# Diagonal of the query–key pair matrix moved from fp32 PE matmuls to a Pool product, a two-part f32r split and ones-matmuls, with pair-keeping reordered

A Trainium2 kernel in raw Bass, reviewed for correctness before it was run.

## The reference

~~~python
import numpy as np
import jax
import jax.numpy as jnp
def _softmax(x, axis=-1):
    return jax.nn.softmax(x, axis=axis)
def _gelu(x):
    return jax.nn.gelu(x, approximate=True)
def _silu(x):
    return jax.nn.silu(x)
def _sigmoid(x):
    return jax.nn.sigmoid(x)
def _layernorm(x, axis=-1, eps=1e-05):
    m = jnp.mean(x, axis=axis, keepdims=True)
    v = jnp.var(x, axis=axis, keepdims=True)
    return (x - m) / jnp.sqrt(v + eps)
def _scatter_add(tgt, idx, src, axis=0):
    return tgt.at[idx].add(src)
def _segment_sum(src, seg, n):
    return jax.ops.segment_sum(src, seg, n)
kernel_name = 'mk_seq_preln_d1_jaxref_r4_15a2a5'
def setup_inputs(seed: int=0):
    np.random.seed(seed)
    _w = jnp.asarray
    def _L0_attn_setup():
        import jax, jax.numpy as jnp
        import numpy as np
        H, DK, DV, GG = (16, 128, 128, 16)
        NG = DK // GG
        SCALE = DK ** (-0.5)
        EPS = 1e-05
        def _short_conv(x, w):
            K = w.shape[1]
            xp = jnp.pad(x, ((0, 0), (K - 1, 0), (0, 0)))
            y = jax.lax.conv_general_dilated(xp, jnp.transpose(w)[:, None, :], (1,), 'VALID', dimension_numbers=('NWC', 'WIO', 'NWC'), feature_group_count=w.shape[0])
            return jax.nn.silu(y)
        def _l2norm(x, eps=1e-06):
            return x * jax.lax.rsqrt(jnp.sum(x * x, -1, keepdims=True) + eps)
        def _forward(hidden_states, Wq, Wk, Wv, conv_q, conv_k, conv_v, Wf1, Wf2, Wb, A_log, dt_bias, Wg, bg, norm_w, Wo):
            B, T, D = hidden_states.shape
            q = _short_conv(hidden_states @ Wq, conv_q).reshape(B, T, H, DK)
            k = _short_conv(hidden_states @ Wk, conv_k).reshape(B, T, H, DK)
            v = _short_conv(hidden_states @ Wv, conv_v).reshape(B, T, H, DV)
            q = _l2norm(q) * SCALE
            k = _l2norm(k)
            g_grouped = (hidden_states @ Wf1 @ Wf2).reshape(B, T, H, NG)
            g_eff = -jnp.exp(A_log)[:, None] * jax.nn.softplus(g_grouped + dt_bias.reshape(H, NG))
            g_eff = jnp.repeat(g_eff, GG, axis=-1)
            beta = jax.nn.sigmoid(hidden_states @ Wb)
            def step(S, inp):
                qt, kt, vt, gt, bt = inp
                S = S * jnp.exp(gt)[..., None]
                err = jnp.einsum('bhk,bhkv->bhv', kt, S)
                delta = bt[..., None] * (vt - err)
                S = S + kt[..., None] * delta[:, :, None, :]
                ot = jnp.einsum('bhk,bhkv->bhv', qt, S)
                return (S, ot)
            tm = lambda x: jnp.moveaxis(x, 1, 0)
            S0 = jnp.zeros((B, H, DK, DV), hidden_states.dtype)
            _, o = jax.lax.scan(step, S0, (tm(q), tm(k), tm(v), tm(g_eff), tm(beta)))
            o = jnp.moveaxis(o, 0, 1)
            gate = (hidden_states @ Wg + bg).reshape(B, T, H, DV)
            y = o * jax.nn.silu(gate)
            y = y * jax.lax.rsqrt(jnp.mean(y * y, -1, keepdims=True) + EPS) * norm_w
            return y.reshape(B, T, H * DV) @ Wo
        key = jax.random.key(seed)
        ks = jax.random.split(key, 16)
        B, T, D = (2, 256, 512)
        KD, VD = (H * DK, H * DV)
        init = lambda k, sh: jax.random.normal(k, sh, jnp.float32) * 0.02
        return {'hidden_states': jax.random.normal(ks[0], (B, T, D), jnp.float32), 'Wq': init(ks[1], (D, KD)), 'Wk': init(ks[2], (D, KD)), 'Wv': init(ks[3], (D, VD)), 'conv_q': init(ks[4], (KD, 4)), 'conv_k': init(ks[5], (KD, 4)), 'conv_v': init(ks[6], (VD, 4)), 'Wf1': init(ks[7], (D, DV)), 'Wf2': init(ks[8], (DV, H * NG)), 'Wb': init(ks[9], (D, H)), 'A_log': jnp.log(jax.random.uniform(ks[10], (H,), jnp.float32, 1.0, 16.0)), 'dt_bias': jnp.zeros((H * NG,), jnp.float32), 'Wg': init(ks[11], (D, VD)), 'bg': jnp.zeros((VD,), jnp.float32), 'norm_w': jnp.ones((DV,), jnp.float32), 'Wo': init(ks[12], (VD, D))}
    _L0_attn_in = _L0_attn_setup()
    def _L0_ffn_setup():
        import jax, jax.numpy as jnp
        import numpy as np
        D_MODEL = 512
        D_FF = 352
        N_EXPERTS = 6
        TOP_K = 2
        B, S = (8, 1024)
        key = jax.random.key(seed)
        ks = jax.random.split(key, 6)
        x = jax.random.normal(ks[0], (B, S, D_MODEL), dtype=jnp.float32)
        W1 = jax.random.normal(ks[1], (N_EXPERTS, D_MODEL, D_FF), dtype=jnp.float32) * 0.02
        b1 = jax.random.normal(ks[2], (N_EXPERTS, D_FF), dtype=jnp.float32) * 0.02
        W2 = jax.random.normal(ks[3], (N_EXPERTS, D_FF, D_MODEL), dtype=jnp.float32) * 0.02
        b2 = jax.random.normal(ks[4], (N_EXPERTS, D_MODEL), dtype=jnp.float32) * 0.02
        gate_W = jax.random.normal(ks[5], (N_EXPERTS, D_MODEL), dtype=jnp.float32) * 0.02
        return {'x': x, 'gate_W': gate_W, 'W1': W1, 'b1': b1, 'W2': W2, 'b2': b2}
    _L0_ffn_in = _L0_ffn_setup()
    _d = {'L0_attn_hidden_states': _L0_attn_in['hidden_states'], 'L0_attn_Wq': _L0_attn_in['Wq'], 'L0_attn_Wk': _L0_attn_in['Wk'], 'L0_attn_Wv': _L0_attn_in['Wv'], 'L0_attn_conv_q': _L0_attn_in['conv_q'], 'L0_attn_conv_k': _L0_attn_in['conv_k'], 'L0_attn_conv_v': _L0_attn_in['conv_v'], 'L0_attn_Wf1': _L0_attn_in['Wf1'], 'L0_attn_Wf2': _L0_attn_in['Wf2'], 'L0_attn_Wb': _L0_attn_in['Wb'], 'L0_attn_A_log': _L0_attn_in['A_log'], 'L0_attn_dt_bias': _L0_attn_in['dt_bias'], 'L0_attn_Wg': _L0_attn_in['Wg'], 'L0_attn_bg': _L0_attn_in['bg'], 'L0_attn_norm_w': _L0_attn_in['norm_w'], 'L0_attn_Wo': _L0_attn_in['Wo'], 'L0_ffn_gate_W': _L0_ffn_in['gate_W'], 'L0_ffn_W1': _L0_ffn_in['W1'], 'L0_ffn_b1': _L0_ffn_in['b1'], 'L0_ffn_W2': _L0_ffn_in['W2'], 'L0_ffn_b2': _L0_ffn_in['b2']}
    _x0 = _d['L0_attn_hidden_states']
    _d['L0_attn_hidden_states'] = jax.random.normal(jax.random.fold_in(jax.random.key(seed), 1), (4, 1024, 512), dtype=_x0.dtype)
    del _x0
    return _d
def reference(L0_attn_hidden_states, L0_attn_Wq, L0_attn_Wk, L0_attn_Wv, L0_attn_conv_q, L0_attn_conv_k, L0_attn_conv_v, L0_attn_Wf1, L0_attn_Wf2, L0_attn_Wb, L0_attn_A_log, L0_attn_dt_bias, L0_attn_Wg, L0_attn_bg, L0_attn_norm_w, L0_attn_Wo, L0_ffn_gate_W, L0_ffn_W1, L0_ffn_b1, L0_ffn_W2, L0_ffn_b2):
    def _L0_attn_ref(hidden_states, Wq, Wk, Wv, conv_q, conv_k, conv_v, Wf1, Wf2, Wb, A_log, dt_bias, Wg, bg, norm_w, Wo):
        import jax, jax.numpy as jnp
        import numpy as np
        H, DK, DV, GG = (16, 128, 128, 16)
        NG = DK // GG
        SCALE = DK ** (-0.5)
        EPS = 1e-05
        def _short_conv(x, w):
            K = w.shape[1]
            xp = jnp.pad(x, ((0, 0), (K - 1, 0), (0, 0)))
            y = jax.lax.conv_general_dilated(xp, jnp.transpose(w)[:, None, :], (1,), 'VALID', dimension_numbers=('NWC', 'WIO', 'NWC'), feature_group_count=w.shape[0])
            return jax.nn.silu(y)
        def _l2norm(x, eps=1e-06):
            return x * jax.lax.rsqrt(jnp.sum(x * x, -1, keepdims=True) + eps)
        def _forward(hidden_states, Wq, Wk, Wv, conv_q, conv_k, conv_v, Wf1, Wf2, Wb, A_log, dt_bias, Wg, bg, norm_w, Wo):
            B, T, D = hidden_states.shape
            q = _short_conv(hidden_states @ Wq, conv_q).reshape(B, T, H, DK)
            k = _short_conv(hidden_states @ Wk, conv_k).reshape(B, T, H, DK)
            v = _short_conv(hidden_states @ Wv, conv_v).reshape(B, T, H, DV)
            q = _l2norm(q) * SCALE
            k = _l2norm(k)
            g_grouped = (hidden_states @ Wf1 @ Wf2).reshape(B, T, H, NG)
            g_eff = -jnp.exp(A_log)[:, None] * jax.nn.softplus(g_grouped + dt_bias.reshape(H, NG))
            g_eff = jnp.repeat(g_eff, GG, axis=-1)
            beta = jax.nn.sigmoid(hidden_states @ Wb)
            def step(S, inp):
                qt, kt, vt, gt, bt = inp
                S = S * jnp.exp(gt)[..., None]
                err = jnp.einsum('bhk,bhkv->bhv', kt, S)
                delta = bt[..., None] * (vt - err)
                S = S + kt[..., None] * delta[:, :, None, :]
                ot = jnp.einsum('bhk,bhkv->bhv', qt, S)
                return (S, ot)
            tm = lambda x: jnp.moveaxis(x, 1, 0)
            S0 = jnp.zeros((B, H, DK, DV), hidden_states.dtype)
            _, o = jax.lax.scan(step, S0, (tm(q), tm(k), tm(v), tm(g_eff), tm(beta)))
            o = jnp.moveaxis(o, 0, 1)
            gate = (hidden_states @ Wg + bg).reshape(B, T, H, DV)
            y = o * jax.nn.silu(gate)
            y = y * jax.lax.rsqrt(jnp.mean(y * y, -1, keepdims=True) + EPS) * norm_w
            return y.reshape(B, T, H * DV) @ Wo
        return _forward(hidden_states, Wq, Wk, Wv, conv_q, conv_k, conv_v, Wf1, Wf2, Wb, A_log, dt_bias, Wg, bg, norm_w, Wo)
    def _L0_ffn_ref(x, gate_W, W1, b1, W2, b2):
        import jax, jax.numpy as jnp
        import numpy as np
        D_MODEL = 512
        D_FF = 352
        N_EXPERTS = 6
        TOP_K = 2
        B, S = (8, 1024)
        gate_logits = jnp.einsum('bd,ed->be', x.mean(axis=1), gate_W)
        gate_probs = jax.nn.softmax(gate_logits, axis=-1)
        topk_vals, topk_idx = jax.lax.top_k(gate_probs, TOP_K)
        topk_vals = topk_vals / topk_vals.sum(axis=-1, keepdims=True)
        W1g = W1[topk_idx]
        b1g = b1[topk_idx]
        W2g = W2[topk_idx]
        b2g = b2[topk_idx]
        h = jnp.einsum('bsd,bkdf->bksf', x, W1g) + b1g[:, :, None, :]
        h = jax.nn.gelu(h, approximate=False)
        eo = jnp.einsum('bksf,bkfd->bksd', h, W2g) + b2g[:, :, None, :]
        return jnp.einsum('bk,bksd->bsd', topk_vals, eo)
    x = L0_attn_hidden_states
    x = x + _L0_attn_ref(_layernorm(x, axis=-1), L0_attn_Wq, L0_attn_Wk, L0_attn_Wv, L0_attn_conv_q, L0_attn_conv_k, L0_attn_conv_v, L0_attn_Wf1, L0_attn_Wf2, L0_attn_Wb, L0_attn_A_log, L0_attn_dt_bias, L0_attn_Wg, L0_attn_bg, L0_attn_norm_w, L0_attn_Wo)
    x = x + _L0_ffn_ref(_layernorm(x, axis=-1), L0_ffn_gate_W, L0_ffn_W1, L0_ffn_b1, L0_ffn_W2, L0_ffn_b2)
    return x
_drawn_inputs = setup_inputs
def setup_inputs(seed=0):
    import zlib
    import numpy as np
    out = dict(_drawn_inputs(seed))
    spreads = {'L0_attn_dt_bias': (0.0, 0.8), 'L0_attn_bg': (0.0, 0.8), 'L0_attn_norm_w': (1.0, 0.6)}
    factors = {'L0_attn_Wq': 8.0,
     'L0_attn_Wk': 8.0,
     'L0_attn_Wv': 8.0,
     'L0_attn_conv_q': 8.0,
     'L0_attn_conv_k': 8.0,
     'L0_attn_conv_v': 8.0,
     'L0_attn_Wf1': 8.0,
     'L0_attn_Wf2': 8.0,
     'L0_attn_Wb': 8.0,
     'L0_attn_A_log': 8.0,
     'L0_attn_Wg': 8.0,
     'L0_attn_Wo': 8.0,
     'L0_ffn_b1': 64.0,
     'L0_ffn_b2': 28.308,
     'L0_ffn_gate_W': 4.872,
     'L0_ffn_W1': 6.223,
     'L0_ffn_W2': 5.695}
    for name, (base, spread) in spreads.items():
        noise = np.random.default_rng([zlib.crc32(name.encode()), seed]).standard_normal(out[name].shape)
        drawn = base * np.exp(spread * noise) if base else spread * noise
        out[name] = jnp.asarray(drawn.astype(out[name].dtype))
    for name, factor in factors.items():
        out[name] = (out[name] * factor).astype(out[name].dtype)
    return out
~~~

## The kernel before

This version passed the check below.

Parts that the change does not touch are left out, as marked.

~~~python
from contextlib import ExitStack
import concourse.bass as bass
from concourse import mybir
P = 128
F32 = mybir.dt.float32
F32R = mybir.dt.float32r
I32 = mybir.dt.int32
U32 = mybir.dt.uint32
ALU = mybir.AluOpType
ACT = mybir.ActivationFunctionType
AX_X = mybir.AxisListType.X
class Step:
    def __init__(self, odd, z=None, par_z=None, z_first=False, a=None, par_a=None, m=None, par_m=None, jm=None,
                 m_first=False, b=None, par_b=None, jb=None, c=None, ends=False, e=None, he=None, je=None):
        self.odd = odd
        self.z, self.par_z, self.z_first = z, par_z, z_first
        self.a, self.par_a = a, par_a
        self.m, self.par_m, self.jm, self.m_first = m, par_m, jm, m_first
        self.b, self.par_b, self.jb = b, par_b, jb
        self.c, self.ends = c, ends
        self.e, self.he, self.je = e, he, je
class Signal:
    def __init__(self, sem, per):
        self.sem, self.per = sem, per
    def at(self, unit, k):
        return unit * self.per + k
def wait_apart(eng, sem, value, passed):
    eng.wait_ge(sem, value)
    eng.sem_inc(passed, 1)
def preln_delta_moe(nc, x, Wq, Wk, Wv, conv_q, conv_k, conv_v, Wf1, Wf2, Wb, A_log, dt_bias, Wg, bg,
                    norm_w, Wo, gate_W, W1, b1, W2, b2, out):
    B, T, D = x.shape
    H = A_log.shape[0]
    HC = Wq.shape[1]
    NG = Wf2.shape[1] // H
    GG = P // NG
    KC = D // P
    J = T // P
    UC = B * P
    TAPS = conv_q.shape[1]
    HALO = TAPS - 1
    LEVELS = 7
    SCALE = float(P) ** -0.5
    L2_EPS, LN_EPS = 1e-6, 1e-5
    E, _, FF = W1.shape
    FCH = [(0, 128), (128, 128), (256, FF - 256)]
    NF = len(FCH)
    assert HC == H * P and UC == 512 and H * NG == P and H % 2 == 0 and J % 2 == 0 and J > 2 and 256 < FF <= 384
    GRAIN = 2.0 ** 46
    assert 1 << LEVELS == P
    PRODUCTS = [(2 * UC - (2 * UC >> l), UC >> l) for l in range(LEVELS + 1)]
    PC = PRODUCTS[-1][0] + PRODUCTS[-1][1]
    y_scratch = nc.dram_tensor("y_scratch", [J, B, P, H, P], F32, kind="Internal").ap()
    beta_scratch = nc.dram_tensor("beta_scratch", [H, J, UC], F32, kind="Internal").ap()
    decay_scratch = nc.dram_tensor("decay_scratch", [H, NG, J, PC], F32, kind="Internal").ap()
    with ExitStack() as whole:
        bank = [whole.enter_context(nc.psum_tensor(f"bank{i}", [P, 512], F32)) for i in range(8)]
        ident = whole.enter_context(nc.sbuf_tensor("ident", [P, P], F32))
        ones = whole.enter_context(nc.sbuf_tensor("ones", [P, P], F32))
        ln_eps = whole.enter_context(nc.sbuf_tensor("ln_eps", [P, 1], F32))
# ... lines 61 to 64 left out
def attention(nc, ctx, env):
# ... lines 66 to 73 left out
    def sb(name, shape, dt=F32):
        return ctx.enter_context(nc.sbuf_tensor(name, shape, dt))
    def sem(name):
        return ctx.enter_context(nc.semaphore(name))
# ... lines 78 to 88 left out
    ZI = sb("ZI", [P, LEVELS - 1, UC], F32R)
# ... lines 90 to 94 left out
    HEAD_LOADS = 8
    head_loaded = sem("head_loaded")
    def load_head(sp, h, par):
# ... lines 98 to 101 left out
        for m, c in enumerate((conv_q, conv_k, conv_v)):
            sp.dma_start(taps[par][:, m, :], c[at, :]).then_inc(head_loaded, 16)
        sp.dma_start(bg_col[par][:], bg.rearrange("(c o) -> c o", o=1)[at, :]).then_inc(head_loaded, 16)
    with ExitStack() as c0:
        def sb0(name, shape, dt=F32):
            return c0.enter_context(nc.sbuf_tensor(name, shape, dt))
        def sem0(name):
            return c0.enter_context(nc.semaphore(name))
# ... lines 110 to 154 left out
        NCONST = 5 + NG
        ATANH = [2.0 / n for n in range(1, 16, 2)]
        SP_STEPS = 4 + len(ATANH)
# ... lines 158 to 189 left out
        @block.gpsimd
        def _(pool):
            nc.gpsimd.memset(ident[:], 0.0).then_inc(pool_steps, 1)
            pool.wait_ge(pool_steps, 1)
            nc.gpsimd.affine_select(out=ident[:], in_=ident[:], compare_op=ALU.not_equal, fill=1.0, base=0,
                                    pattern=[[-1, P]], channel_multiplier=1).then_inc(pool_steps, 1)
# ... lines 196 to 198 left out
            nc.gpsimd.memset(l2_eps[:], L2_EPS)
            nc.gpsimd.memset(level_mask[:], GRAIN).then_inc(pool_steps, 1)
            nc.gpsimd.memset(all_pairs[:, 1], 0.0)
            nc.gpsimd.memset(state[:], 0.0)
            pool.wait_ge(pool_steps, 3)
            nc.gpsimd.tensor_copy(ident_r[:], ident[:])
            nc.gpsimd.tensor_copy(ones_r[:], ones[:])
# ... lines 206 to 212 left out
            for l in range(LEVELS):
                half, blocks = 1 << l, P >> (l + 1)
                m = level_mask[:, l, :].rearrange("p (b m s) -> p b m s", b=B, m=blocks)
                nc.gpsimd.affine_select(out=m, in_=m, compare_op=ALU.is_ge, fill=0.0, base=0,
                                        pattern=[[0, B], [-2 * half, blocks], [0, half]],
                                        channel_multiplier=1).then_inc(pool_steps, 1)
                pool.wait_ge(pool_steps, 4 + 2 * l)
                nc.gpsimd.affine_select(out=m, in_=m, compare_op=ALU.is_ge, fill=0.0, base=half - 1,
                                        pattern=[[0, B], [2 * half, blocks], [0, half]],
                                        channel_multiplier=-1).then_inc(pool_steps, 1)
            with pool.Fori(0, J) as j:
                pool.wait_ge(decay_ready, j + 1)
                for l in range(LEVELS):
                    if l > 0:
                        pool.wait_ge(products_ready, j * LEVELS + l)
                    (at, n), (to, _) = PRODUCTS[l:l + 2]
                    pair = decay[:, at:at + n].rearrange("p (m two) -> p m two", two=2)
# ... lines 230 to 282 left out
        def _(act):
# ... lines 284 to 293 left out
            def chunk(j, first):
                for k in range(KC):
                    act.wait_ge(x_transposed, j * KC + (k + 1))
                    nc.scalar.activation(xT[:, k, bass.ds(j * UC, UC)], bank[k][:], ACT.Copy).then_inc(xT_ready, 1)
                act.wait_ge(beta_logits_done, j + 1)
                if not first:
                    act.wait_ge(beta_steps, j * 2 - 1)
                nc.scalar.activation(b_exp[:], bank[5][0:H, :], ACT.Exp, scale=-1.0).then_inc(beta_exp_ready, 1)
                act.wait_ge(f1_done, j + 1)
                nc.scalar.activation(f1_sb[:], bank[4][:], ACT.Copy).then_inc(f1_ready, 1)
                if not first:
                    decays(j - 1)
# ... lines 306 to 325 left out
        def _(pe):
            pe.wait_ge(pool_steps, 2)
            pe.wait_ge(consts_loaded, 16 * NCONST)
            with pe.Fori(0, J // 2) as jj:
                for p in range(2):
# ... lines 331 to 346 left out
                    pe.wait_ge(f1_ready, j + 1)
                    nc.tensor.matmul(bank[6][:], wf2[:], f1_sb[:], start=True, stop=True).then_inc(f2_done, 1)
    pre = sb("pre", [P, 3, B, HALO + P])
    conv = sb("conv", [P, 3, B, P])
    silu = sb("silu", [P, 2, UC])
    v_u = sb("v_u", [P, UC])
    gate = sb("gate", [P, UC])
    squares = sb("squares", [P, 2, UC], F32R)
    squares_rest = sb("squares_rest", [P, 2, UC], F32R)
    rnorm = sb("rnorm", [P, 2, UC])
    decay_u = [sb(f"decay_u{p}", [P, PC]) for p in range(2)]
    beta_u = sb("beta_u", [P, UC])
    q_hat, k_hat = silu[:, 0], silu[:, 1]
    KQ = sb("KQ", [P, 2, UC])
    KQ_scan = sb("KQ_scan", [P, 2, UC])
    KR = sb("KR", [P, UC])
    X = [sb(f"X{p}", [P, UC], F32R) for p in range(2)]
# ... lines 364 to 372 left out
    y_sq = sb("y_sq", [P, UC])
    y_rn = sb("y_rn", [P, UC])
    y_out = y_rn
    REFINEMENTS = 2
    dve_waits_passed, pool_waits_passed = sem("dve_waits_passed"), sem("pool_waits_passed")
    unit_loaded = signal("unit_loaded", 32)
    y_stored = sem("y_stored")
    qk_projected = signal("qk_projected", 2)
    v_projected = signal("v_projected", 1)
    gate_projected = signal("gate_projected", 1)
    sums_done = signal("sums_done", 2)
    diag_done = signal("diag_done", 1)
    level_done = signal("level_done", LEVELS)
    z_done = signal("z_done", LEVELS - 1)
    x_done = signal("x_done", LEVELS - 1)
    t_done = signal("t_done", LEVELS - 1)
    k_transposed = signal("k_transposed", 1)
    u_done = signal("u_done", 1)
    product_done = signal("product_done", REFINEMENTS)
    correction_done = signal("correction_done", REFINEMENTS)
    o_state_done = signal("o_state_done", 1)
    delta_done = signal("delta_done", 1)
    o_done = signal("o_done", 1)
    s_done = signal("s_done", 1)
    y_sums_done = signal("y_sums_done", 1)
# ... lines 398 to 404 left out
    hats_ready = signal("hats_ready", 1)
    unit_ready = signal("unit_ready", 1)
    scaled = signal("scaled", LEVELS)
    pairs_ready = signal("pairs_ready", LEVELS + 1)
    t1_ready = signal("t1_ready", 1)
    x1_ready = signal("x1_ready", 1)
# ... lines 411 to 414 left out
    scan_ready = signal("scan_ready", 1)
    pairs_kept = signal("pairs_kept", 1)
    silu_ready = signal("silu_ready", 2)
    squares_ready = signal("squares_ready", 2)
# ... lines 419 to 434 left out
    def wait(eng, sig, unit, k):
        eng.wait_ge(sig.sem, sig.at(unit, k))
    def cols(b):
        return slice(b * P, (b + 1) * P)
    def half_cols(b):
# ... lines 440 to 470 left out
    def _(sp):
# ... lines 472 to 483 left out
        for u in range(1, H * J):
            h, j = u // J, u % J
            if j == 2 and 1 <= h < H - 1:
                load_next(h, h % 2)
            wait(sp, unit_ready, u - 1, 1)
            if u >= 2:
                wait(sp, keys_scaled, u - 2, LEVELS)
# ... lines 491 to 493 left out
    def _(pe):
        def step(s):
            z, a, m, b, c = s.z, s.a, s.m, s.b, s.c
            def project(w, ks):
# ... lines 498 to 501 left out
                if ks[0] == 0:
                    if w == 0 and s.z_first:
                        pe.wait_ge(head_loaded, z * (16 * HEAD_LOADS // J) + 16 * HEAD_LOADS)
                    if w == 0:
                        if m is not None:
                            wait(pe, v_pre_ready, m, 1)
                        elif a is not None:
                            wait(pe, qk_pre_ready, a, 1)
                    elif w == 1:
                        if b is not None:
                            wait(pe, gate_ready, b, 1)
                        elif a is not None:
                            wait(pe, qk_pre_ready, a, 2)
                    elif w == 2:
                        if a is not None:
                            wait(pe, qk_pre_ready, a, 1)
                        else:
                            wait(pe, v_pre_ready, b, 1)
                    elif a is not None:
                        wait(pe, qk_pre_ready, a, 2)
                    else:
                        wait(pe, gate_ready, c, 1)
                for k in ks:
                    last = nc.tensor.matmul(bank[w % 2][:], weights[par][:, w, k, :],
                                            xT[:, k, u % J * UC:(u % J + 1) * UC], start=k == 0, stop=k == KC - 1)
                if ks[-1] == KC - 1:
                    last.then_inc(done.sem, 1)
            def diagonal():
                if m is None:
                    return
                wait(pe, unit_ready, m, 1)
                if b is not None:
                    wait(pe, k_rows_ready, b, 1)
                for i in range(B):
                    last = nc.tensor.matmul(bank[4][:, cols(i)], KR[:, cols(i)], q_hat[:, cols(i)], start=True, stop=True)
                last.then_inc(diag_done.sem, 1)
            def level(l):
                if m is None:
                    return
                if l == 0:
                    wait(pe, unit_ready, m, 1)
                else:
                    wait(pe, scaled, m, l)
                    wait(pe, keys_scaled, m, l)
                    wait(pe, pairs_ready, m, l)
                to = bank[3 + l % 2][:].rearrange("p (k b m s) -> p k b m s", k=2, b=B, s=1 << l)
                for i in range(B):
                    last = nc.tensor.matmul(to[:, :, i], KR[:, cols(i)], halves(KQ[:, :, cols(i)], l, 1),
                                            start=True, stop=True)
                last.then_inc(level_done.sem, 1)
            def transpose_pairs():
                if m is None:
                    return
                wait(pe, pairs_ready, m, 2)
                if b is not None:
                    wait(pe, x_ready, b, LEVELS - 1)
                for i in range(B):
                    last = nc.tensor.matmul(bank[5][:, cols(i)], pairs[:, 0, cols(i)], ident_r[:], start=True, stop=True)
                last.then_inc(t_done.sem, 1)
            def inverse_z(l):
# ... lines 562 to 567 left out
                for i in range(B):
                    last = nc.tensor.matmul(bank[5][:, half_cols(i)], pairs[:, l, cols(i)], halves(T_inv[:, cols(i)], l, 0),
                                            start=True, stop=True)
                last.then_inc(z_done.sem, 1)
            def inverse_xt(l):
# ... lines 573 to 577 left out
                else:
                    wait(pe, x1_ready, b, 1)
                    if a is not None:
                        wait(pe, sums_taken, a - 1, 2)
                    if c is not None and c >= 1:
                        pe.wait_ge(y_sums_free, c)
                if l < LEVELS - 1:
# ... lines 585 to 592 left out
            def sums(which):
# ... lines 594 to 603 left out
                nc.tensor.matmul(bank[2][:], ones_r[:], squares_rest[:, which, :], start=False,
                                 stop=True).then_inc(sums_done.sem, 1)
            def apply_inverse(u, to):
                for i in range(B):
# ... lines 608 to 638 left out
            def refine(u, n):
                if u is None:
                    return
                if n == 0:
                    wait(pe, pairs_kept, u, 1)
                    wait(pe, delta_ready, u, 1)
                else:
# ... lines 646 to 655 left out
            def output():
# ... lines 657 to 659 left out
                for i in range(B):
                    last = nc.tensor.matmul(bank[6][:, cols(i)], delta[:, cols(i)], pairs_scan[c % 2][:, 1, cols(i)],
                                            start=False, stop=i == B - 1, skip_group_check=True)
                last.then_inc(o_done.sem, 1)
            def next_state():
                if c is None:
                    return
                for i in range(B):
                    last = nc.tensor.matmul(bank[7][:, cols(i)], k_rows[c % 2][:, cols(i)], delta[:, cols(i)], start=True,
                                            stop=True)
                last.then_inc(s_done.sem, 1)
            def transpose_keys():
                if m is None:
                    return
                wait(pe, keys_scaled, m, LEVELS)
                wait(pe, pairs_ready, m, LEVELS)
                for i in range(B):
                    last = nc.tensor.transpose(bank[4][:, cols(i)], KR[:, cols(i)], ident[:])
                last.then_inc(k_transposed.sem, 1)
            def y_sums():
                if c is None:
                    return
                if a is not None:
                    wait(pe, sums_taken, a, 2)
                wait(pe, y_sq_ready, c, 1)
                nc.tensor.matmul(bank[2][:], mean_ones[:], y_sq[:], start=True, stop=True).then_inc(y_sums_done.sem, 1)
            correct_by_residual(0)
            project(2, (0, 1))
            inverse_z(1)
            project(2, (2,))
            diagonal()
            level(0)
            inverse_xt(1)
            refine(c, 1)
            project(2, (3,))
            inverse_z(2)
            level(1)
            project(3, (0,))
            inverse_xt(2)
            correct_by_residual(1)
            project(3, (1,))
            inverse_z(3)
            project(3, (2,))
            level(2)
            inverse_xt(3)
            output()
            project(3, (3,))
# ... lines 707 to 736 left out
    def _(dve):
        dve.sem_inc(state_ready.sem, 1)
        def step(s):
# ... lines 740 to 761 left out
            def scale(l):
# ... lines 763 to 765 left out
                if l == 0:
                    wait(dve, unit_ready, m, 1)
                else:
                    wait(dve, scaled, m, l)
                blocks = UC >> (l + 1)
                pair = products(1 - s.odd, l).rearrange("p (m two) -> p m two", two=2)
                second_halves = halves(KQ[:], l, 1)
                nc.vector.tensor_tensor(second_halves, second_halves,
                                        pair[:, :, 0:1].unsqueeze(1).to_broadcast([P, 2, blocks, 1 << l]),
                                        ALU.mult).then_inc(scaled.sem, 1)
            def keep_diagonal():
                if m is None:
                    return
                wait_apart(dve, diag_done.sem, diag_done.at(m, 1), dve_waits_passed)
                if b is not None:
                    wait_apart(dve, pairs_kept.sem, pairs_kept.at(b, 1), dve_waits_passed)
                nc.vector.copy_predicated(by_batch(all_pairs[:, 1]), on_each_batch(ident[:].bitcast(I32)),
                                          by_batch(bank[4][:])).then_inc(pairs_ready.sem, 1)
            def keep_pairs(l):
                if m is None:
                    return
                src = bank[3 + l % 2][:].rearrange("p (k m s) -> p k m s", k=2, s=1 << l)
                mask = level_mask[:, l].rearrange("p (m s) -> p m s", s=1 << l)
                wait_apart(dve, pairs_ready.sem, pairs_ready.at(m, l + 1), dve_waits_passed)
                nc.vector.copy_predicated(halves(all_pairs[:], l, 1),
                                          mask.bitcast(I32).unsqueeze(1).to_broadcast([P, 2, UC >> (l + 1), 1 << l]), src)
                if b is not None:
                    if l == 0:
                        wait(dve, x1_ready, b, 1)
                        wait(dve, t_done, b, 1)
                    else:
                        wait(dve, z_done, b, l)
                nc.vector.scalar_tensor_tensor(halves(pairs[:, l], l, 1), src[:, 0], 1.0 / GRAIN, mask, ALU.mult,
                                               ALU.mult).then_inc(pairs_ready.sem, 1)
            def first_inverse():
                if m is None:
# ... lines 802 to 831 left out
            def next_state():
# ... lines 833 to 837 left out
                else:
                    wait(dve, chunk_decay_ready, c, 1)
                    for i in range(B):
                        last = nc.vector.scalar_tensor_tensor(state[:, cols(i)], state[:, cols(i)], chunk_decay[c % 2][:, i:i + 1],
                                                              bank[7][:, cols(i)], ALU.mult, ALU.add)
                    last.then_inc(state_ready.sem, 1)
            def keep_chunk_decay():
# ... lines 845 to 853 left out
            def hats():
                if a is None:
                    return
                wait(dve, rnorm_ready, a, 2)
                nc.vector.tensor_tensor(k_hat, silu[:, 1], rnorm[:, 1], ALU.mult)
                nc.vector.scalar_tensor_tensor(q_hat, silu[:, 0], SCALE, rnorm[:, 0], ALU.mult,
                                               ALU.mult).then_inc(hats_ready.sem, 1)
            def unit_inputs():
# ... lines 862 to 864 left out
                wait(dve, hats_ready, a, 1)
                if m is not None:
                    wait(dve, k_transposed, m, 1)
                nc.vector.tensor_tensor(KR[:], k_hat, beta_u[:], ALU.mult)
                if m is not None:
                    wait(dve, scan_ready, m, 1)
                decay = products(s.odd, 0)
                nc.vector.scalar_tensor_tensor(KQ[:, 0], k_hat, -1.0, decay, ALU.mult, ALU.mult)
                nc.vector.tensor_tensor(KQ[:, 1], q_hat, decay, ALU.mult).then_inc(unit_ready.sem, 1)
            halo(m, s.m_first, b, v_conv_steps, TAPS - 1, slice(2, 3), v_halo_ready)
            correct_delta(0)
            add_identity_to_z(1)
            keep_diagonal()
            scale(0)
            keep_pairs(0)
            normalised_output()
            take_residual(c, 1)
            add_identity_to_z(2)
            convolve(0, (1,))
            scale(1)
            keep_pairs(1)
            convolve(0, (2,))
            correct_delta(1)
            add_identity_to_z(3)
            scale(2)
            keep_pairs(2)
            convolve(0, (3,))
            convolve(1, (1,))
            gated_output()
            add_identity_to_z(4)
# ... lines 895 to 916 left out
    def _(act):
        def step(s):
            z, a, m, b, c, e = s.z, s.a, s.m, s.b, s.c, s.e
            def take_projection(w):
# ... lines 921 to 928 left out
                nc.scalar.activation(pre[:, w, :, HALO:HALO + P], by_batch(bank[w % 2][:]),
                                     ACT.Copy).then_inc(ready.sem, 1)
            def first_tap(w):
                u, before, par = (z, a, s.par_z) if w < 2 else (m, b, s.par_m)
# ... lines 933 to 938 left out
                if before is not None:
                    if w < 2:
                        wait(act, squares_rest_ready, before, w + 1)
                    else:
                        wait(act, v_silu_ready, before, 1)
                nc.scalar.activation(conv[:, w], pre[:, w, :, 0:P], ACT.Copy,
                                     scale=taps[par][:, w, 0:1]).then_inc(tapped.sem, 1)
            def silu_squares(w):
                if a is None:
                    return
                wait(act, qk_conv_steps, a, (w + 1) * (TAPS - 1))
                if w == 0 and m is not None:
                    wait(act, diag_done, m, 1)
                    wait(act, unit_ready, m, 1)
                nc.scalar.activation(silu[:, w], conv[:, w].rearrange("p b t -> p (b t)"),
                                     ACT.Silu).then_inc(silu_ready.sem, 1)
                wait(act, silu_ready, a, w + 1)
                nc.scalar.activation(squares[:, w], silu[:, w], ACT.Square).then_inc(squares_ready.sem, 1)
            def silu_v():
                if b is None:
                    return
                wait(act, v_conv_steps, b, TAPS - 1)
                nc.scalar.activation(v_u[:], conv[:, 2].rearrange("p b t -> p (b t)"),
                                     ACT.Silu).then_inc(v_silu_ready.sem, 1)
            def silu_gate():
                if b is None:
                    return
                wait(act, gate_projected, b, 1)
                nc.scalar.activation(gate[:], bank[1][:], ACT.Silu, bias=bg_col[s.par_b][:, 0:1]).then_inc(gate_ready.sem, 1)
            def inverse_norm(w):
                if a is None:
                    return
                wait(act, sums_done, a, w + 1)
                if w == 0 and m is not None:
                    wait(act, unit_ready, m, 1)
                nc.scalar.activation(rnorm[:, w], bank[2][:], ACT.Ln, bias=l2_eps[:, 0:1]).then_inc(sums_taken.sem, 1)
                wait(act, sums_taken, a, w + 1)
                nc.scalar.activation(rnorm[:, w], rnorm[:, w], ACT.Exp, scale=-0.5).then_inc(rnorm_ready.sem, 1)
            def take_t(l):
                if b is None:
                    return
                wait(act, t_done, b, l + 1)
                nc.scalar.activation(halves(T_inv[:], l, 0), bank[5][:, 0:UC // 2].rearrange("p (m s) -> p m s", s=1 << l),
                                     ACT.Copy).then_inc(t_ready.sem, 1)
            def take_x(l):
                if b is None:
                    return
                wait(act, x_done, b, l)
                nc.scalar.activation(halves(X[b % 2][:], l, 1), bank[2][:, 0:UC // 2].rearrange("p (m s) -> p m s", s=1 << l),
                                     ACT.Copy).then_inc(x_ready.sem, 1)
            def take_right_side():
                if b is None:
                    return
                wait(act, u_done, b, 1)
                nc.scalar.activation(U_r[:], bank[7][:], ACT.Copy).then_inc(u_ready.sem, 1)
                nc.scalar.activation(U_sb[:], bank[7][:], ACT.Copy).then_inc(u_kept.sem, 1)
            def take_delta():
                if b is None:
                    return
                wait(act, delta_done, b, 1)
                nc.scalar.activation(delta[:], bank[7][:], ACT.Copy).then_inc(delta_ready.sem, 1)
            def square_output():
                if c is None:
# ... lines 1002 to 1004 left out
            def keep_scaled():
# ... lines 1006 to 1008 left out
                if b is not None:
                    wait(act, o_state_done, b, 1)
                nc.scalar.activation(KQ_scan[:], KQ[:], ACT.Copy).then_inc(scan_ready.sem, 1)
            def keep_rows():
                if m is None:
                    return
                wait(act, k_transposed, m, 1)
                nc.scalar.activation(k_rows[m % 2][:], bank[4][:], ACT.Copy).then_inc(k_rows_ready.sem, 1)
            def keep_all_pairs():
                if m is None:
                    return
                wait(act, pairs_ready, m, LEVELS + 1)
                nc.scalar.activation(pairs_scan[m % 2][:], all_pairs[:], ACT.Copy).then_inc(pairs_kept.sem, 1)
            def inverse_rms():
                if c is None:
                    return
                if c >= 1:
                    act.wait_ge(y_stored, 16 * c)
                wait(act, y_sums_done, c, 1)
                nc.scalar.activation(y_rn[:], bank[2][:], ACT.Ln, bias=ln_eps[:, 0:1]).then_inc(y_sums_free, 1)
                act.wait_ge(y_sums_free, c + 1)
                nc.scalar.activation(y_rn[:], y_rn[:], ACT.Exp, scale=-0.5).then_inc(y_rn_ready.sem, 1)
            def store_output():
                if e is None:
                    return
                wait(act, y_ready, e, 1)
                act.dma_start(y_scratch[s.je, :, :, s.he, :].rearrange("b v t -> v b t"),
                              by_batch(y_out[:])).then_inc(y_stored, 16)
            silu_v()
            take_t(1)
            take_x(1)
            store_output()
            take_projection(2)
            first_tap(2)
            take_t(2)
            take_x(2)
            take_t(3)
            take_x(3)
            silu_squares(0)
            square_output()
            silu_gate()
            take_t(4)
# ... lines 1051 to 1069 left out
        act.wait_ge(y_stored, 16 * H * J)
    @block.gpsimd
    def _(pool):
        def scale_keys(u, odd, l):
            if l == 0:
                wait_apart(pool, unit_ready.sem, unit_ready.at(u, 1), pool_waits_passed)
            else:
                wait_apart(pool, scaled.sem, scaled.at(u, l), pool_waits_passed)
                wait_apart(pool, keys_scaled.sem, keys_scaled.at(u, l), pool_waits_passed)
            wait_apart(pool, level_done.sem, level_done.at(u, l + 1), pool_waits_passed)
            first_halves = halves(KR[:], l, 0)
            second = products(odd, l).rearrange("p (m two) -> p m two", two=2)[:, :, 1:2]
            nc.gpsimd.tensor_tensor(first_halves, first_halves, second.to_broadcast([P, UC >> (l + 1), 1 << l]),
                                    ALU.mult).then_inc(keys_scaled.sem, 1)
        def squares_left(u, w):
            if u is None:
                return
            wait_apart(pool, silu_ready.sem, silu_ready.at(u, w + 1), pool_waits_passed)
            nc.gpsimd.tensor_tensor(conv[:, w].rearrange("p b t -> p (b t)"), silu[:, w], silu[:, w],
                                    ALU.mult).then_inc(square_ready.sem, 1)
            wait_apart(pool, square_ready.sem, square_ready.at(u, w + 1), pool_waits_passed)
            wait_apart(pool, squares_ready.sem, squares_ready.at(u, w + 1), pool_waits_passed)
            nc.gpsimd.tensor_tensor(squares_rest[:, w], conv[:, w].rearrange("p b t -> p (b t)"), squares[:, w],
                                    ALU.subtract).then_inc(squares_rest_ready.sem, 1)
        def first_x(u, before):
            wait_apart(pool, pairs_ready.sem, pairs_ready.at(u, 2), pool_waits_passed)
            if before is not None:
                wait_apart(pool, correction_done.sem, correction_done.at(before, REFINEMENTS), pool_waits_passed)
            nc.gpsimd.tensor_tensor(X[u % 2][:], pairs[:, 0], ident_each[:], ALU.add).then_inc(x1_ready.sem, 1)
        def step(s):
            if s.m is None:
                squares_left(s.a, 0)
                squares_left(s.a, 1)
                return
            for l in range(LEVELS):
                if l >= LEVELS - 2:
                    squares_left(s.a, l - (LEVELS - 2))
                scale_keys(s.m, 1 - s.odd, l)
                if l == 1:
                    first_x(s.m, s.c)
        walk(pool, step)
def mixture(nc, ctx, env):
    (x, Wo, gate_W, W1, b1, W2, b2, out, y_scratch, bank, ident, ones, ln_eps) = (env[n] for n in (
        "x", "Wo", "gate_W", "W1", "b1", "W2", "b2", "out", "y_scratch", "bank", "ident", "ones", "ln_eps"))
    (B, T, D, H, KC, J, E, FF, FCH, NF, LN_EPS) = (env[n] for n in (
        "B", "T", "D", "H", "KC", "J", "E", "FF", "FCH", "NF", "LN_EPS"))
    TOP = 2
    HALVES = T // 512
    GROUPS = HALVES * TOP * NF
    LAST = FCH[-1][1]
    BIAS_ROW = LAST
    assert LAST < P and LAST % 32 == 0
    QUARTERS = 4
    HQ = H // QUARTERS
    SUM_AT, LOGITS_AT, EXPS_AT, SPREAD_AT = 0, min(1, J - 2), min(2, J - 2), J - 2
    def sb(name, shape, dt=F32):
        return ctx.enter_context(nc.sbuf_tensor(name, shape, dt))
    def sem(name):
        return ctx.enter_context(nc.semaphore(name))
# ... lines 1129 to 1186 left out
    EXPERT_LOADS = 16 * TOP * 3
    FIRST_LOADS = 16 * 3
    ROUTE_STEPS = 7
    block = ctx.enter_context(nc.Block())
    @block.sync
    def _(sp):
# ... lines 1193 to 1198 left out
        def load_experts(b):
# ... lines 1200 to 1204 left out
            for n, e in enumerate(chosen):
                at = bass.ds(e, 1)
                sp.dma_start(w1[:, n], W1[at].rearrange("a (k p) f -> p (a k) f", p=P)).then_inc(first_loaded[n], 16)
                sp.dma_start(b1_col[:, n, 0:2], b1[at, 0:256].rearrange("a (c p) -> p (a c)", p=P),
                             allow_slow_non_contiguous=True).then_inc(first_loaded[n], 16)
                sp.dma_start(b1_col[0:LAST, n, 2:3], b1[at, 256:FF].rearrange("a p -> p a"),
                             allow_slow_non_contiguous=True).then_inc(first_loaded[n], 16)
            for n, e in enumerate(chosen):
                at = bass.ds(e, 1)
                sp.dma_start(w2[:, n, 0:2], W2[at, 0:256, :].rearrange("a (c p) d -> p (a c) d", p=P)).then_inc(experts_loaded, 16)
                sp.dma_start(w2[0:LAST, n, 2], W2[at, 256:FF, :].rearrange("a p d -> (a p) d")).then_inc(experts_loaded, 16)
                sp.dma_start(w2[BIAS_ROW:BIAS_ROW + 1, n, 2], b2[at, :]).then_inc(experts_loaded, 16)
        load_tile(0, 0)
        wo_rows = Wo.rearrange("(h v) d -> v h d", v=P)
# ... lines 1219 to 1221 left out
        for k in range(KC):
            sp.dma_start(gate_w[:, k, :], gate_W.rearrange("e (k p) -> p k e", p=P)[:, k, :],
                         allow_slow_non_contiguous=True).then_inc(gate_loaded, 16)
        for j in range(2, J):
            load_tile(0, j)
# ... lines 1227 to 1233 left out
    def _(pe):
# ... lines 1235 to 1261 left out
        def spread_share(b):
            pe.wait_ge(share_ready, b + 1)
            nc.tensor.matmul(bank[7][:, 0:TOP], ones[0:1, :], share[:], start=True, stop=True).then_inc(share_spread, 1)
        def widen(b, t, n, c):
            g = (t * TOP + n) * NF + c
# ... lines 1267 to 1316 left out
    def _(dve):
        def take_tile(b, j):
# ... lines 1319 to 1328 left out
            if n >= 2:
                dve.wait_ge(xn_transposed, n - 1)
            nc.vector.tensor_scalar(xn[p][:], x1[b % 2][:, j], mv[:, 0:1], rstd[:], ALU.subtract, ALU.mult).then_inc(xn_ready, 1)
        def sum_tokens(b):
            dve.wait_ge(xnT_ready, b * J + J)
# ... lines 1334 to 1397 left out
    def _(act):
# ... lines 1399 to 1404 left out
        def take_transposed(b, j):
            act.wait_ge(xn_transposed, b * J + j + 1)
            nc.scalar.activation(xnT[b % 2][:, :, j * P:(j + 1) * P], bank[2 + j % 2][:].rearrange("p (k t) -> p k t", k=KC),
                                 ACT.Copy).then_inc(xnT_ready, 1)
        def exponents(b):
            act.wait_ge(route_steps, b * ROUTE_STEPS + 3)
# ... lines 1411 to 1447 left out
_INS = ["hidden_states", "Wq", "Wk", "Wv", "conv_q", "conv_k", "conv_v", "Wf1", "Wf2", "Wb", "A_log", "dt_bias", "Wg",
        "bg", "norm_w", "Wo"]
_INS = ["L0_attn_" + n for n in _INS] + ["L0_ffn_" + n for n in ("gate_W", "W1", "b1", "W2", "b2")]
def kernel(**inputs):
# ... lines 1452 to 1457 left out
    for name in _INS:
        a = _np.ascontiguousarray(inputs[name])
        arrays[f"in_{name}"] = a
        args.append(nc.dram_tensor(f"in_{name}", a.shape, _mybir.dt.from_np(a.dtype), kind="ExternalInput").ap())
    shape = inputs["L0_attn_hidden_states"].shape
    args.append(nc.dram_tensor("out_0", shape, _mybir.dt.from_np(_np.dtype("float32")), kind="ExternalOutput").ap())
# ... lines 1464 to 1467 left out
~~~

## The change

Only the diagonal of each chunk's key–query matrix is kept from bank 4, so four fp32 matmuls for it are wasteful. The change forms the elementwise product of `KR` and `q_hat` on Pool and splits it into an f32r part and its remainder. Two f32r ones-matmuls then sum it over partitions, reusing `rnorm[:, 1]`, `squares[:, 1]` and `squares_rest[:, 1]` while they are idle. The diagonal moves after level 0 on PE and DVE, so the longer Pool–ACT–Pool chain is hidden behind other work.

~~~diff
--- before.py
+++ after.py
@@ -381,8 +381,11 @@
     v_projected = signal("v_projected", 1)
     gate_projected = signal("gate_projected", 1)
     sums_done = signal("sums_done", 2)
     diag_done = signal("diag_done", 1)
+    diag_product_ready = signal("diag_product_ready", 1)
+    diag_rounded = signal("diag_rounded", 1)
+    diag_rest_ready = signal("diag_rest_ready", 1)
     level_done = signal("level_done", LEVELS)
     z_done = signal("z_done", LEVELS - 1)
     x_done = signal("x_done", LEVELS - 1)
     t_done = signal("t_done", LEVELS - 1)
@@ -528,23 +531,22 @@
                     last.then_inc(done.sem, 1)
             def diagonal():
                 if m is None:
                     return
-                wait(pe, unit_ready, m, 1)
+                wait(pe, diag_rest_ready, m, 1)
                 if b is not None:
                     wait(pe, k_rows_ready, b, 1)
-                for i in range(B):
-                    last = nc.tensor.matmul(bank[4][:, cols(i)], KR[:, cols(i)], q_hat[:, cols(i)], start=True, stop=True)
-                last.then_inc(diag_done.sem, 1)
+                nc.tensor.matmul(bank[4][:], ones_r[:], squares[:, 1, :], start=True, stop=False)
+                nc.tensor.matmul(bank[4][:], ones_r[:], squares_rest[:, 1, :], start=False, stop=True).then_inc(diag_done.sem, 1)
             def level(l):
                 if m is None:
                     return
                 if l == 0:
                     wait(pe, unit_ready, m, 1)
                 else:
                     wait(pe, scaled, m, l)
                     wait(pe, keys_scaled, m, l)
-                    wait(pe, pairs_ready, m, l)
+                    wait(pe, pairs_ready, m, max(l, 2))
                 to = bank[3 + l % 2][:].rearrange("p (k b m s) -> p k b m s", k=2, b=B, s=1 << l)
                 for i in range(B):
                     last = nc.tensor.matmul(to[:, :, i], KR[:, cols(i)], halves(KQ[:, :, cols(i)], l, 1),
                                             start=True, stop=True)
@@ -686,12 +688,12 @@
             correct_by_residual(0)
             project(2, (0, 1))
             inverse_z(1)
             project(2, (2,))
-            diagonal()
             level(0)
             inverse_xt(1)
             refine(c, 1)
+            diagonal()
             project(2, (3,))
             inverse_z(2)
             level(1)
             project(3, (0,))
@@ -776,18 +778,20 @@
             def keep_diagonal():
                 if m is None:
                     return
                 wait_apart(dve, diag_done.sem, diag_done.at(m, 1), dve_waits_passed)
-                if b is not None:
-                    wait_apart(dve, pairs_kept.sem, pairs_kept.at(b, 1), dve_waits_passed)
+                wait_apart(dve, pairs_ready.sem, pairs_ready.at(m, 1), dve_waits_passed)
                 nc.vector.copy_predicated(by_batch(all_pairs[:, 1]), on_each_batch(ident[:].bitcast(I32)),
                                           by_batch(bank[4][:])).then_inc(pairs_ready.sem, 1)
             def keep_pairs(l):
                 if m is None:
                     return
                 src = bank[3 + l % 2][:].rearrange("p (k m s) -> p k m s", k=2, s=1 << l)
                 mask = level_mask[:, l].rearrange("p (m s) -> p m s", s=1 << l)
-                wait_apart(dve, pairs_ready.sem, pairs_ready.at(m, l + 1), dve_waits_passed)
+                if l >= 1:
+                    wait_apart(dve, pairs_ready.sem, pairs_ready.at(m, l + 1), dve_waits_passed)
+                elif b is not None:
+                    wait_apart(dve, pairs_kept.sem, pairs_kept.at(b, 1), dve_waits_passed)
                 nc.vector.copy_predicated(halves(all_pairs[:], l, 1),
                                           mask.bitcast(I32).unsqueeze(1).to_broadcast([P, 2, UC >> (l + 1), 1 << l]), src)
                 if b is not None:
                     if l == 0:
@@ -873,13 +877,13 @@
                 nc.vector.tensor_tensor(KQ[:, 1], q_hat, decay, ALU.mult).then_inc(unit_ready.sem, 1)
             halo(m, s.m_first, b, v_conv_steps, TAPS - 1, slice(2, 3), v_halo_ready)
             correct_delta(0)
             add_identity_to_z(1)
-            keep_diagonal()
             scale(0)
             keep_pairs(0)
             normalised_output()
             take_residual(c, 1)
+            keep_diagonal()
             add_identity_to_z(2)
             convolve(0, (1,))
             scale(1)
             keep_pairs(1)
@@ -952,9 +956,17 @@
                     wait(act, unit_ready, m, 1)
                 nc.scalar.activation(silu[:, w], conv[:, w].rearrange("p b t -> p (b t)"),
                                      ACT.Silu).then_inc(silu_ready.sem, 1)
                 wait(act, silu_ready, a, w + 1)
+                if w == 1 and m is not None:
+                    wait(act, diag_done, m, 1)
                 nc.scalar.activation(squares[:, w], silu[:, w], ACT.Square).then_inc(squares_ready.sem, 1)
+            def round_diagonal():
+                if m is None:
+                    return
+                wait(act, sums_done, m, 2)
+                wait(act, diag_product_ready, m, 1)
+                nc.scalar.activation(squares[:, 1], rnorm[:, 1], ACT.Copy).then_inc(diag_rounded.sem, 1)
             def silu_v():
                 if b is None:
                     return
                 wait(act, v_conv_steps, b, TAPS - 1)
@@ -970,8 +982,10 @@
                     return
                 wait(act, sums_done, a, w + 1)
                 if w == 0 and m is not None:
                     wait(act, unit_ready, m, 1)
+                if w == 1 and m is not None:
+                    wait(act, diag_rest_ready, m, 1)
                 nc.scalar.activation(rnorm[:, w], bank[2][:], ACT.Ln, bias=l2_eps[:, 0:1]).then_inc(sums_taken.sem, 1)
                 wait(act, sums_taken, a, w + 1)
                 nc.scalar.activation(rnorm[:, w], rnorm[:, w], ACT.Exp, scale=-0.5).then_inc(rnorm_ready.sem, 1)
             def take_t(l):
@@ -1034,8 +1048,9 @@
                 wait(act, y_ready, e, 1)
                 act.dma_start(y_scratch[s.je, :, :, s.he, :].rearrange("b v t -> v b t"),
                               by_batch(y_out[:])).then_inc(y_stored, 16)
             silu_v()
+            round_diagonal()
             take_t(1)
             take_x(1)
             store_output()
             take_projection(2)
@@ -1090,8 +1105,15 @@
             wait_apart(pool, square_ready.sem, square_ready.at(u, w + 1), pool_waits_passed)
             wait_apart(pool, squares_ready.sem, squares_ready.at(u, w + 1), pool_waits_passed)
             nc.gpsimd.tensor_tensor(squares_rest[:, w], conv[:, w].rearrange("p b t -> p (b t)"), squares[:, w],
                                     ALU.subtract).then_inc(squares_rest_ready.sem, 1)
+        def diagonal_product(u):
+            wait_apart(pool, unit_ready.sem, unit_ready.at(u, 1), pool_waits_passed)
+            nc.gpsimd.tensor_tensor(rnorm[:, 1], KR[:], q_hat, ALU.mult).then_inc(diag_product_ready.sem, 1)
+        def diagonal_left(u):
+            wait_apart(pool, diag_product_ready.sem, diag_product_ready.at(u, 1), pool_waits_passed)
+            wait_apart(pool, diag_rounded.sem, diag_rounded.at(u, 1), pool_waits_passed)
+            nc.gpsimd.tensor_tensor(squares_rest[:, 1], rnorm[:, 1], squares[:, 1], ALU.subtract).then_inc(diag_rest_ready.sem, 1)
         def first_x(u, before):
             wait_apart(pool, pairs_ready.sem, pairs_ready.at(u, 2), pool_waits_passed)
             if before is not None:
                 wait_apart(pool, correction_done.sem, correction_done.at(before, REFINEMENTS), pool_waits_passed)
@@ -1100,8 +1122,10 @@
             if s.m is None:
                 squares_left(s.a, 0)
                 squares_left(s.a, 1)
                 return
+            diagonal_product(s.m)
+            diagonal_left(s.m)
             for l in range(LEVELS):
                 if l >= LEVELS - 2:
                     squares_left(s.a, l - (LEVELS - 2))
                 scale_keys(s.m, 1 - s.odd, l)
~~~

## The check

The check is the build for the chip, then a run in the instruction-level simulator with its race detector on. The run must end, and the outputs must be finite and agree with the reference within bounds. The ways it can end:

A. it passes
B. a data race: two accesses to the same memory (SBUF, PSUM or DRAM) that nothing orders, a PSUM bank conflict among them
C. a semaphore race: a wait that different increments can meet, or an increment or clear that is not ordered with a wait and can change what the wait sees
D. deadlock or hang: instructions wait on each other for ever, whether the build finds the cycle, the simulator stops, or the run times out
E. NaN or inf turns up in an output or on the way
F. wrong values: finite, but they differ from the reference by more than the check allows
G. a read of memory that was never written or still holds another tile's data, or an access out of bounds
H. the build refuses the kernel: no space, an operand or instruction that the hardware rules do not allow, or a check of the builder such as low-precision accumulation
I. the chip stops the program with an error

## The review, before the run

**Value.** `bank[4]` now holds, on every partition, the sum over p of `KR[p,t]*q_hat[p,t]`. `copy_predicated` with `ident` keeps the entry where partition equals t, which is the same number as the old matmul's diagonal. The f32r part plus the f32r-rounded remainder leaves an error near fp32 rounding, and the existing `sums` uses the same recipe. Shapes are [128,128] by [128,512] into one full bank.

**`rnorm[:, 1]`.** Pool writes it after `unit_ready(m)`, which follows DVE's `hats`, its last reader. ACT reads it after `diag_product_ready`. Pool reads it again after waits on both the product and `diag_rounded`. The next writer, `inverse_norm(1)`, waits for `diag_rest_ready(m)`. Closed.

**`squares[:, 1]`.** `round_diagonal` waits `sums_done(m, 2)`, so PE's norm sums are finished; Pool's read of it in `squares_left` feeds those sums. The next writer, `silu_squares(1)`, has the new wait on `diag_done(m)`. PE's read follows `diag_rounded` by way of Pool and `diag_rest_ready`. Closed.

**`squares_rest[:, 1]`.** `diagonal_left` follows `diag_rounded`, hence `sums_done(m, 2)`. The next write in `squares_left(a, 1)` waits `squares_ready(a, 2)`, which follows `diag_done(m)`. Closed.

**`KR` and `q_hat`.** Pool multiplies before its own in-place `scale_keys`, and `diagonal_left` waits for completion of the product in between. DVE rewrites `KR` only after `k_transposed(m)`, which needs all seven `keys_scaled`. ACT overwrites `q_hat` after `diag_done(m)`. Closed.

**`pairs_ready` numbering, the riskiest edit.** The order was diagonal #1, level l at #l+2. Now level 0 is #1, the diagonal is #2, and level l is still #l+2 for l ≥ 1; the total stays 8.
- Level 1 needs bank 4 free of the diagonal. It now waits for `max(l, 2)` = 2.
- Level 2 waits 2, which includes level 0's read of bank 3. Level 3 waits 3, which is level 1.
- `keep_pairs(1)` waits 2, after the diagonal; `keep_diagonal` waits 1, after level 0.
- `first_x` and `transpose_pairs` wait 2, which still implies that `pairs[:, 0]` is written.
- `keep_all_pairs` still waits 8.

**`all_pairs`.** The first writer is now `keep_pairs(0)`, and the `pairs_kept(b)` wait moved there with it. The `elif` covers every step that has a previous unit.

**Banks.** `diagonal` still waits `k_rows_ready(b)` before it overwrites bank 4. Level 0 writes bank 3 after `unit_ready(m)`, as before; the dropped `k_rows_ready` ordering in front of it concerned bank 4 only. The two new matmuls form one start/stop group with nothing between them.

**Deadlock.** Pool's product needs only `unit_ready(m)`, from the previous step. ACT rounds right after `silu_v`, in front of `take_t(1)`. In the old order `take_t(1)` already depended on `unit_ready(m)`, through PE's diagonal ahead of `inverse_xt(1)`, so no backward edge is added. PE runs level 0, `inverse_xt(1)`, `refine(c, 1)`, `diagonal`. DVE runs `scale(0)`, `keep_pairs(0)`, output, `take_residual(c, 1)`, `keep_diagonal`: the same order. ACT's `silu_squares(0)` wait on `diag_done` comes after `take_projection(2)`, whose last matmul follows the diagonal on PE. The first unit (b is None) and the tail (a is None) skip only waits that have no counterpart.

**Counts.** Each of the three new signals gets one increment per unit, and every wait uses k = 1. `pool_waits_passed` reaches about 31 × 128 = 3968, below `unit_loaded` at 32 × 128 = 4096.

**Build.** Pool touches SBUF only. Dtypes match `squares_left`, and ACT's Copy writes an f32r tile as elsewhere. Three more semaphores should fit.

**Least trusted.** The `pairs_ready` renumbering together with the omitted lines: `scale` must carry the `level_done` wait that `keep_pairs` relies on, `sums` must wait `squares_rest_ready`, and `refine` must stay off bank 4. The old version needed all three as well, and it passed.

Chances: A 87%, B 5%, C 1%, D 3%, E 0.5%, F 1.5%, G 0.5%, H 1%, I 0.5%.

Forecast: A

## The result

The version passed the check. It also gave the right result on a Trainium2 chip.

## An earlier try

An earlier version of this change failed with a data race:

~~~text
RaceCondition: Single-core race (core 0)
WRITE(all_pairs) without proper synchronization with prior op WRITE(all_pairs) which is DVE instruction #233, but this WRITE is only synchronized with DVE instructions through #230.
Prior Instruction I-31865 : DVE CopyPredicated out=[dt.float32@all_pairs_set+1:[[1024, 128], [2, 512]]] in=[dt.int32@level_mask_set:[[1792, 128], [0, 2], [1, 256]], dt.float32@bank3_set:[[512, 128], [1, 512]]] 
Current Instruction I-31869 : DVE CopyPredicated out=[dt.float32@all_pairs_set+512:[[1024, 128], [1, 512]]] in=[dt.int32@ident_set:[[128, 128], [0, 4], [1, 128]], dt.float32@bank4_set:[[512, 128], [1, 512]]]  update:S[pairs_ready]++1
~~~

From that version to this one:

~~~diff
--- before.py
+++ after.py
@@ -773,18 +773,19 @@
                 pair = products(1 - s.odd, l).rearrange("p (m two) -> p m two", two=2)
                 second_halves = halves(KQ[:], l, 1)
                 nc.vector.tensor_tensor(second_halves, second_halves,
                                         pair[:, :, 0:1].unsqueeze(1).to_broadcast([P, 2, blocks, 1 << l]),
                                         ALU.mult).then_inc(scaled.sem, 1)
             def keep_diagonal():
                 if m is None:
                     return
                 wait_apart(dve, diag_done.sem, diag_done.at(m, 1), dve_waits_passed)
+                wait_apart(dve, pairs_ready.sem, pairs_ready.at(m, 1), dve_waits_passed)
                 nc.vector.copy_predicated(by_batch(all_pairs[:, 1]), on_each_batch(ident[:].bitcast(I32)),
                                           by_batch(bank[4][:])).then_inc(pairs_ready.sem, 1)
             def keep_pairs(l):
                 if m is None:
                     return
                 src = bank[3 + l % 2][:].rearrange("p (k m s) -> p k m s", k=2, s=1 << l)
                 mask = level_mask[:, l].rearrange("p (m s) -> p m s", s=1 << l)
                 if l >= 1:
                     wait_apart(dve, pairs_ready.sem, pairs_ready.at(m, l + 1), dve_waits_passed)
~~~

## Which parts matter

Each of these was run through the same check:

- the change without its part at lines 694 to 789 (from `project(2, (3,))`) of the kernel before: deadlocked ("DeadlockException: Deadlock detected! / simulate(): machine quiescent with 21 timeline(s) still parked — deadlock: /   core 0 I-1667: parked on DeviceAcquire { device: Engine { engine: PE, component: WAIT_STAGE }, role: OTHER, parts: DeviceParts { mask: 65535, mode: 0 } }")
- the change without its part at lines 1038 to 1104 (from `take_t(1)`) of the kernel before: deadlocked ("DeadlockException: Deadlock detected! / simulate(): machine quiescent with 13 timeline(s) still parked — deadlock: /   core 0 I-1664: parked on DeviceAcquire { device: Engine { engine: PE, component: WAIT_STAGE }, role: OTHER, parts: DeviceParts { mask: 65535, mode: 0 } }")

## Why

**Two overlapping DVE writes of `all_pairs`.** This is the only place where a run isolates one line. In DVE code order, `keep_pairs(0)` comes before `keep_diagonal()`. The earlier try's message gives the two outputs: offset 1, step 2, 512 elements (odd columns 1 to 1023), and offset 512, 512 elements. They overlap in the upper half, `all_pairs[:, 1]`.

Without a wait, the second write was "only synchronized with DVE instructions through #230", while the first was #233. The added line is `wait_apart(dve, pairs_ready.sem, pairs_ready.at(m, 1), dve_waits_passed)`. Increment 1 is on the `scalar_tensor_tensor` that follows level 0's copy, so waiting for it covers that copy. Program order on one engine was not enough.

The two masks never select the same element: level 0 keeps row 2m in column 2m+1, and `ident` keeps the diagonal. The race was therefore reported on access patterns. Whether it could have given a wrong value is not run.

**The new numbering of `pairs_ready`.** Level 0 is now 1, the diagonal 2, and level l stays l+2 for l ≥ 1.
- `keep_pairs(1)` waits for 2, so its write follows the diagonal's.
- `keep_pairs(0)` must no longer wait for 1, because that increment is now its own.
- PE's `wait(pe, pairs_ready, m, max(l, 2))` makes level 1, which writes bank 4, wait for the DVE read of the diagonal there. With plain `l`, level 1 would need only level 0's increment of `pairs_ready`. No printed line would then order its write after `keep_diagonal`'s read (not run).

**First run with a part left out.** By the hunk line numbers, lines 694 to 789 hold the new `diagonal()` call on PE and the edits in `keep_diagonal` and `keep_pairs`. The old call is still removed, so PE never issues the diagonal and `diag_done` never rises. `keep_pairs(0)` also regains its wait for `pairs_ready` 1. On DVE that waiter comes first; its own increment and `keep_diagonal` stand behind it. Either fault is enough to hang, and the run does not separate them.

**Second run with a part left out.** Lines 1038 to 1104 hold the `round_diagonal()` call and both Pool functions with their calls. On PE, `diagonal()` comes after `level(0)`, `inverse_xt(1)` and `refine(c, 1)`. It waits for `diag_rest_ready`, which no instruction then increments. The printed message says PE is parked, which fits, but it does not name the semaphore.

**The borrowed buffers.** Pool writes `rnorm[:, 1]` after `unit_ready(m)`, hence after `hats` has read it. `round_diagonal` and `diagonal_left` follow one another through `diag_product_ready` and `diag_rounded`. PE reads `squares[:, 1]` and `squares_rest[:, 1]` before `diag_done`.

ACT waits for `diag_done` in `silu_squares(0)` and, newly, for `w == 1`. If w=0 runs first on ACT, the second wait adds no order by reading. The same holds for the new wait in `inverse_norm(1)`, since `diag_done` comes after `diag_rest_ready`. Removing either is not run.

**`KR`.** Level 0 now precedes the diagonal on PE, and Pool scales `KR` in place after level 0. The diagonal keeps the unscaled keys because Pool forms the product first, and `diagonal_left` waits for `diag_product_ready` before `scale_keys` starts.

**Numerics.** `ones_r` sums the rounded part and the remainder in one start/stop group on bank 4. The passing check and the right result on the chip support the values. How large the split's error is has not been shown.

## On a chip

The result states that this version also gave the right result on a Trainium2 chip, so little is left open for these inputs. A clean result there would not by itself have cleared the earlier try. The Trainium skill's page "VectorE: DVE Perf Modes" reports stale same-engine reads when no semaphore stands between two consecutive DVE operations, and says that one operation in between removed them. In the earlier try a `scalar_tensor_tensor` stood between the two copies, and nothing shown measures two overlapping DVE writes.

## The review in hindsight

The forecast was right. The deciding step was to renumber `pairs_ready` from end to end and match each wait to its increment; the review also named that renumbering as the place deserving least trust. The one line between this version and the earlier race sits there.

One gap is in how that line was explained, though the step itself was right. The review says only "`keep_diagonal` waits 1, after level 0", as an item of numbering. Its `all_pairs` paragraph covers the first writer and the `pairs_kept` wait. It never says that two copies on one engine write overlapping patterns and need a semaphore between them. The earlier try shows that without the wait the race detector reports these two writes. The two output patterns, `halves(all_pairs[:], l, 1)` and `all_pairs[:, 1]`, would have shown the overlap by reading.

The review was right that the new waits on `diag_done` and `diag_rest_ready` order the borrowed buffers; it did not note that the wait in `silu_squares(0)` may already cover them.

## What to carry to other kernels

When an instruction moves past another on DVE, ACT or Pool, list what both read and write, and check that a semaphore wait or an explicit drain stands between overlapping patterns of which at least one is a write. Program order did not satisfy the race detector here, even though the masks select different elements. When increments of one counter change order, check the number in every wait on it again, on every engine, and look for a wait whose own increment now stands behind it. A value moved to new producers needs every producer, call and consumer together; leaving out one side here ended in a deadlock.
